# A change to a kernel

A Trainium2 kernel in raw Bass. Each change is traced through the code before it is run; then its result is given, and at the end why.

## The inputs

The reference program's inputs, by name, type and shape:

~~~text
x: float32 [4, 512, 256]
cond_1024: float32 [4, 256]
ctx_1024: float32 [4, 1601, 256]
L0_xcond_w_ada: float32 [256, 2304]
L0_xcond_b_ada: float32 [2304]
L0_xcond_w_qkv: float32 [256, 768]
L0_xcond_b_qkv: float32 [768]
L0_xcond_w_so: float32 [256, 256]
L0_xcond_b_so: float32 [256]
L0_xcond_w_q: float32 [256, 256]
L0_xcond_b_q: float32 [256]
L0_xcond_w_kv: float32 [256, 512]
L0_xcond_b_kv: float32 [512]
L0_xcond_w_co: float32 [256, 256]
L0_xcond_b_co: float32 [256]
L0_xcond_w_m1: float32 [256, 2048]
L0_xcond_b_m1: float32 [2048]
L0_xcond_w_m2: float32 [1024, 256]
L0_xcond_b_m2: float32 [256]
~~~

## The kernel

This version passes the check below. Parts that the changes do not touch are left out, as marked.

~~~python
from contextlib import ExitStack
import concourse.bass as bass
from concourse import mybir
F32 = mybir.dt.float32
BF16 = mybir.dt.bfloat16
ALU = mybir.AluOpType
ACT = mybir.ActivationFunctionType
AX_X = mybir.AxisListType.X
P = 128
HEADS = 16
HD = 16
TOPK = 16
SHIFT = 64
COMBO = 6
PARTS = 3
KROWS = COMBO * HD
BROWS = KROWS + PARTS
LOWEST = -3.4028234663852886e38
BIG = 2.0 ** 100
EPS = 1e-6
def build(nc, x, cond, ctx, w_ada, b_ada, w_qkv, b_qkv, w_so, b_so, w_q, b_q, w_kv, b_kv,
          w_co, b_co, w_m1, b_m1, w_m2, b_m2, out):
    B, L, C = x.shape
    LC = ctx.shape[1]
    HID = w_m2.shape[0]
    KC = C // P
    NT = L // P
    NK = -(-LC // P)
    KLAST = LC - (NK - 1) * P
    U = B * HEADS
# ... lines 31 to 34 left out
    with ExitStack() as top:
# ... lines 36 to 39 left out
        def sbuf(stack, name, shape, dt=F32):
            return stack.enter_context(nc.sbuf_tensor(unique(name), shape, dt))
        def psum(stack, name, shape, dt=F32):
            return stack.enter_context(nc.psum_tensor(unique(name), shape, dt))
# ... lines 44 to 47 left out
        def set_to_one(eng):
            for s in fresh:
                eng.sem_inc(s, 1)
            fresh.clear()
        def at(count):
            return count + 1
        s_held = top.enter_context(nc.semaphore("s_held"))
        qs_d = nc.dram_tensor("qs_d", [PARTS, U * HD, L], BF16)
        ks_d = nc.dram_tensor("ks_d", [PARTS, U * HD, L], BF16)
        vs_d = nc.dram_tensor("vs_d", [U, P, NT * HD], F32)
        qc_d = nc.dram_tensor("qc_d", [PARTS, U * HD, L], BF16)
        kc_d = nc.dram_tensor("kc_d", [PARTS, U * HD, LC], BF16)
        vc_d = nc.dram_tensor("vc_d", [U, P, NK * HD], F32)
        os_d = nc.dram_tensor("os_d", [2, U * HD, L], F32)
        oc_d = nc.dram_tensor("oc_d", [2, U * HD, L], F32)
        xs = sbuf(top, "xs", [P, B, NT, C])
        ident = sbuf(top, "ident", [P, P])
        identb = sbuf(top, "identb", [P, P], BF16)
# ... lines 66 to 70 left out
        with ExitStack() as s:
# ... lines 72 to 82 left out
            s_x, s_w, s_e, s_d, s_slb = (sem(s, n) for n in ("s_x", "s_w", "s_e", "s_d", "s_slb"))
# ... lines 84 to 87 left out
            def _(sp):
# ... lines 89 to 103 left out
            def _(pool):
# ... lines 105 to 111 left out
                nc.gpsimd.tensor_copy(identb[:, :], ident[:, :]).then_inc(s_id, 1)
                nc.gpsimd.tensor_scalar(negbig[:, :], ident[:, :], -BIG, None, ALU.mult).then_inc(s_id, 1)
            @block.scalar
            def _(act):
                act.wait_ge(s_w, at(16 * (KC + 3)))
                nc.scalar.activation(e[:, :, :], condT[:, :, :], ACT.Exp, scale=-1.0).then_inc(s_e, 1)
            @block.vector
            def _(dve):
                nc.vector.memset(ones[:, :], 1.0).then_inc(s_one, 1)
                dve.wait_ge(s_e, at(1))
                nc.vector.tensor_scalar(d[:, :, :], e[:, :, :], 1.0, None, ALU.add).then_inc(s_d, 1)
# ... lines 123 to 133 left out
                for b in range(B):
                    nc.vector.tensor_tensor(modT[:, :, b], psM[:, 0:NMOD, b], bac[:, :], ALU.add).then_inc(s_mc, 1)
                dve.wait_ge(s_mc, at(B))
                for part in (1, 4, 7):
                    m = modT[:, part * KC:(part + 1) * KC, :]
                    nc.vector.tensor_scalar(m, m, 1.0, None, ALU.add).then_inc(s_mc, 1)
# ... lines 140 to 143 left out
            def _(pe):
# ... lines 145 to 173 left out
        def norm_vector(dve, t, b, added=None, adds=NT):
            for w in range(NT):
                if added is not None:
                    dve.wait_ge(added, at(adds * b + w + 1))
                    dve.sem_inc(s_held, 1)
                nc.vector.bn_stats(t["st"][:, w, :], xs[:, b, w, :]).then_inc(t["stats"], 1)
            for w in range(NT):
                dve.wait_ge(t["stats"], at(NT * b + w + 1))
                dve.sem_inc(s_held, 1)
# ... lines 183 to 188 left out
        def norm_pool(pool, t, b):
            pool.wait_ge(t["aggr"], at(NT * (b + 1)))
            pool.wait_ge(t["xnorm"], at(NT * b))
            pool.sem_inc(s_held, 1)
            nc.gpsimd.tensor_scalar(t["ve"][:, :], t["mv"][:, :, 1], EPS, None, ALU.add).then_inc(t["var"], 1)
# ... lines 194 to 209 left out
        def split_buffers(s):
            t = {"psP": [psum(s, f"psP{k}", [P, L]) for k in range(2)],
                 "T": [sbuf(s, f"T{k}", [P, L]) for k in range(2)],
                 "R": [sbuf(s, f"R{k}", [P, L]) for k in range(2)],
                 "Pt": [sbuf(s, f"Pt{k}", [P, PARTS, L], BF16) for k in range(2)]}
# ... lines 215 to 228 left out
        def split_vector(dve, t, b, J, j, n):
# ... lines 230 to 232 left out
            dve.wait_ge(t["parted"][j % 2], at(16 * PARTS * (J // 2 * b + j // 2)))
# ... lines 234 to 243 left out
        def split_sync(sp, t, b, J, j, n, dram, chunk, c0):
            sp.wait_ge(t["part3"], at(J * b + j + 1))
            sp.sem_inc(s_held, 1)
            for a in range(PARTS):
# ... lines 248 to 262 left out
        def add_vector(dve, t, b, J, j, w, which):
# ... lines 264 to 269 left out
            nc.vector.tensor_tensor(xt, xt, t["tmp"][j % 2][:, :], ALU.add).then_inc(t["added"], 1)
# ... lines 271 to 281 left out
        with ExitStack() as s:
# ... lines 283 to 294 left out
            def _(sp):
# ... lines 296 to 299 left out
                with sp.Fori(0, B) as b:
# ... lines 301 to 305 left out
                for k in range(2):
                    sp.wait_ge(f["parted"][k], at(16 * PARTS * B * J // 2))
                sp.wait_ge(s_vd, at(16 * B))
            @block.gpsimd
            def _(pool):
                with pool.Fori(0, B) as b:
# ... lines 312 to 315 left out
            def _(dve):
# ... lines 317 to 319 left out
                with dve.Fori(0, B) as b:
# ... lines 321 to 324 left out
            def _(act):
                act.wait_ge(s_bs, at(2))
                with act.Fori(0, B) as b:
# ... lines 328 to 331 left out
                    for w in range(NT):
                        act.wait_ge(s_v, at(NT * b + w + 1))
                        nc.scalar.copy(vh[:, :, w, :], head_major(psV[w % 2][:, 0:C])).then_inc(s_vc, 1)
            @block.tensor
            def _(pe):
                pe.wait_ge(s_w, at(48))
                with pe.Fori(0, B) as b:
# ... lines 339 to 350 left out
        with ExitStack() as s:
# ... lines 352 to 355 left out
            cs = sbuf(s, "cs", [P, NK, C])
            cT = sbuf(s, "cT", [P, KC, NK * P])
            vh = sbuf(s, "vh", [P, HEADS, NK, HD])
# ... lines 359 to 362 left out
            GT = 512 // P
            NG = -(-NK // GT)
            J = KC * NG
            gw = [min(GT * P, LC - g * GT * P) for g in range(NG)]
            rows = [min(P, LC - kt * P) for kt in range(NK)]
            block = s.enter_context(nc.Block())
            @block.sync
            def _(sp):
# ... lines 371 to 374 left out
                with sp.Fori(0, B) as b:
                    sp.wait_ge(s_turned, at(KC * NG * b))
                    cb = ctx[bass.ds(b, 1), :, :].rearrange("o r c -> (o r) c")
                    sp.dma_start(cs[:, 0:NK - 1, :],
                                 cb[0:(NK - 1) * P, :].rearrange("(t p) c -> p t c", p=P)).then_inc(s_c, 16)
                    sp.dma_start(cs[0:KLAST, NK - 1, :], cb[(NK - 1) * P:LC, :]).then_inc(s_c, 16)
                    for j in range(J):
                        split_sync(sp, f, b, J, j, gw[j // KC], kc_d, j % KC, (j // KC) * GT * P)
                    sp.wait_ge(s_vc, at(NK * (b + 1)))
                    sp.dma_start(vc_d[bass.ds(b * HEADS, HEADS), :, :].rearrange("h p n -> p h n"),
                                 vh[:, :, :, :].rearrange("p h w d -> p h (w d)")).then_inc(s_vd, 16)
                for k in range(2):
                    sp.wait_ge(f["parted"][k], at(16 * PARTS * B * J // 2))
                sp.wait_ge(s_vd, at(16 * B))
            @block.gpsimd
            def _(pool):
                nc.gpsimd.memset(vh[KLAST // 32 * 32:P, :, NK - 1, :], 0.0).then_inc(s_z, 1)
                pool.wait_ge(s_z, at(1))
                with pool.Fori(0, B) as b:
# ... lines 394 to 396 left out
            def _(dve):
                with dve.Fori(0, B) as b:
                    dve.wait_ge(s_v, at(NK * b))
# ... lines 400 to 407 left out
            def _(act):
                act.wait_ge(s_w, at(48))
                act.wait_ge(s_z, at(1))
                with act.Fori(0, B) as b:
# ... lines 412 to 414 left out
                    for kt in range(NK):
                        act.wait_ge(s_v, at(NK * b + kt + 1))
                        nc.scalar.copy(vh[0:rows[kt], :, kt, :],
                                       head_major(psV[kt % 2][0:rows[kt], 0:C])).then_inc(s_vc, 1)
            @block.tensor
            def _(pe):
                pe.wait_ge(s_w, at(48))
                with pe.Fori(0, B) as b:
                    pe.wait_ge(s_c, at(32 * (b + 1)))
                    for g in range(NG):
                        for k in range(KC):
                            pe.wait_ge(s_ct, at(J * b if g == 0 else J * b + KC * (g - 1) + k + 1))
                            for kt in range(g * GT, min(NK, (g + 1) * GT)):
                                r = rows[kt]
                                tr = nc.tensor.transpose(psX[k][:, (kt - g * GT) * P:(kt - g * GT) * P + r],
                                                         cs[0:r, kt, k * P:(k + 1) * P], ident[0:r, 0:r])
                            tr.then_inc(s_turned, 1)
# ... lines 432 to 436 left out
                    for kt in range(NK):
                        r = rows[kt]
                        pe.wait_ge(s_vc, at(NK * b if kt < 2 else NK * b + kt - 1))
                        nc.tensor.matmul(psV[kt % 2][0:r, 0:C], ones[0:1, 0:r], bv[:, :], start=True, stop=False)
                        for k in range(KC):
                            mm = nc.tensor.matmul(psV[kt % 2][0:r, 0:C], cT[:, k, kt * P:kt * P + r],
# ... lines 443 to 446 left out
        def parts_of_minus(pool, s_chain, n0, m, nm, r1, mp):
            for n in range(5):
                pool.wait_ge(s_chain, at(n0 + n))
                if n == 0:
                    pool.sem_inc(s_held, 1)
                    ins = nc.gpsimd.tensor_scalar(nm, m, -1.0, None, ALU.mult)
                elif n == 1:
                    pool.sem_inc(s_held, 1)
                    ins = nc.gpsimd.tensor_copy(mp[0], nm)
                elif n == 2:
                    ins = nc.gpsimd.tensor_tensor(r1, nm, mp[0], ALU.subtract)
                elif n == 3:
                    pool.sem_inc(s_held, 1)
                    ins = nc.gpsimd.tensor_copy(mp[1], r1)
                else:
                    ins = nc.gpsimd.tensor_tensor(mp[2], r1, mp[1], ALU.subtract)
                ins.then_inc(s_chain, 1)
        def set_ones(dve, s_set, Ks, VOs, beside_v):
            for K in Ks:
                nc.vector.memset(K[KROWS:P, :], 1.0).then_inc(s_set, 1)
            for VO in VOs:
                nc.vector.memset(VO, 0.0).then_inc(s_set, 1)
            dve.wait_ge(s_set, at(len(Ks) + len(VOs)))
            for v in beside_v:
                nc.vector.memset(v, 1.0).then_inc(s_set, 1)
        with ExitStack() as s:
            G = 4
            NG = U // G
            LOADS = 2 * COMBO + 1
            Q = [sbuf(s, f"Q{y}", [P, G * L], BF16) for y in range(2)]
            K = [sbuf(s, f"K{y}", [P, G * L], BF16) for y in range(2)]
            V = [sbuf(s, f"V{y}", [P, G, NT * HD]) for y in range(2)]
            VO = [sbuf(s, f"VO{y}", [P, G * NT, 4 * HD]) for y in range(2)]
# ... lines 480 to 482 left out
            nm = sbuf(s, "nm", [P, G * NT])
            r1 = sbuf(s, "r1", [P, G * NT])
            mp = [sbuf(s, f"mp{y}", [P, G * NT, PARTS], BF16) for y in range(2)]
            psS = [psum(s, f"psS{y}", [P, L]) for y in range(2)]
            psT = psum(s, "psT", [P, G * L], BF16)
            psB = [psum(s, f"psB{y}", [P, L]) for y in range(2)]
# ... lines 489 to 491 left out
            (s_set, s_vo, s_sc, s_mx, s_chain, s_mt, s_qb, s_b, s_e, s_pv, s_ol) = (
                sem(s, n) for n in ("s_set", "s_vo", "s_sc", "s_mx", "s_chain", "s_mt", "s_qb", "s_b", "s_e",
                                    "s_pv", "s_ol"))
            block = s.enter_context(nc.Block())
            def groups(eng, body):
                with eng.Fori(0, NG // 2 - 1) as i:
# ... lines 498 to 502 left out
            def _(sp):
                set_to_one(sp)
                def load(g, y):
                    for c in range(COMBO):
                        sp.dma_start(Q[y][c * HD:(c + 1) * HD, :].rearrange("d (u l) -> d u l", l=L),
                                     qs_d[QPART[c], bass.ds(g * (G * HD), G * HD), :]
                                     .rearrange("(u d) l -> d u l", d=HD)).then_inc(s_ld[y], 16)
                        sp.dma_start(K[y][c * HD:(c + 1) * HD, :].rearrange("d (u l) -> d u l", l=L),
                                     ks_d[KPART[c], bass.ds(g * (G * HD), G * HD), :]
                                     .rearrange("(u d) l -> d u l", d=HD)).then_inc(s_ld[y], 16)
                    sp.dma_start(V[y][:, :, :], vs_d[bass.ds(g * G, G), :, :].rearrange("u p n -> p u n")
                                 ).then_inc(s_ld[y], 16)
                def body(g, y, more):
                    for r in range(G // 2):
                        n = g * 2 + r
                        sp.wait_ge(s_ol, at(n + 1))
                        sp.sem_inc(s_held, 1)
# ... lines 520 to 524 left out
                with sp.Fori(0, NG // 2 - 1) as i:
# ... lines 526 to 534 left out
            def _(pool):
                def front(g, i, y):
                    pool.wait_ge(s_ld[y], at(16 * LOADS * (i + 1)))
                    pool.sem_inc(s_held, 1)
                    for r in range(2):
                        vo = VO[y][:, :, :].rearrange("p (u w) n -> p u w n", w=NT)[:, r:G:2, :, r * HD:(r + 1) * HD]
                        v = V[y][:, r:G:2, :].rearrange("p u (w d) -> p u w d", d=HD)
                        nc.gpsimd.tensor_copy(vo, v).then_inc(s_vo, 1)
                    pool.wait_ge(s_mx, at(G * (g + 1)))
                    parts_of_minus(pool, s_chain, 5 * g, mx[y][:, :], nm[:, :], r1[:, :],
                                   [mp[y][:, :, a] for a in range(PARTS)])
                pool.wait_ge(s_set, at(8))
                front(0, 0, 0)
                with pool.Fori(0, NG // 2 - 1) as i:
                    front(2 * i + 1, i, 1)
                    front(2 * i + 2, i + 1, 0)
                front(NG - 1, NG // 2 - 1, 1)
            @block.vector
            def _(dve):
                beside_v = [(VO[y][:, :, :].rearrange("p (u w) n -> p u w n", w=NT)[:, r:G:2, :, :], 2 + r)
                            for y in range(2) for r in range(2)]
                set_ones(dve, s_set, K, [VO[y][:, :, :] for y in range(2)],
                         [v[:, :, :, c * HD:(c + 1) * HD] for v, c in beside_v])
                def front(g, y):
                    for j in range(G):
                        dve.wait_ge(s_sc, at(G * g + j + 1))
                        nc.vector.tensor_reduce(mx[y][:, j * NT:(j + 1) * NT],
                                                psS[j % 2][:, :].rearrange("p (w k) -> p w k", k=P),
                                                AX_X, ALU.max).then_inc(s_mx, 1)
                front(0, 0)
                with dve.Fori(0, NG // 2 - 1) as i:
                    front(2 * i + 1, 1)
                    dve.wait_ge(s_chain, at(5 * (2 * i + 1)))
                    front(2 * i + 2, 0)
                    dve.wait_ge(s_chain, at(5 * (2 * i + 2)))
                front(NG - 1, 1)
            @block.scalar
            def _(act):
                def body(g, y, more):
                    act.wait_ge(s_mt, at(g + 1))
                    nc.scalar.copy(Q[y][KROWS:BROWS, :], psT[0:PARTS, :]).then_inc(s_qb, 1)
                    for j in range(G):
                        n = g * G + j
                        act.wait_ge(s_pv, at(G * g if j < 2 else n - 1))
                        act.wait_ge(s_b, at(n + 1))
                        nc.scalar.activation(W[:, j % 2, :], psB[j % 2][:, :], ACT.Exp).then_inc(s_e, 1)
                        if j % 2:
                            r = j // 2
                            act.wait_ge(s_pv, at(n + 1))
                            act.wait_ge(s_st[r], at(32 * g))
                            nc.scalar.copy(OL[r][:, :], psO[r][0:4 * HD, :]).then_inc(s_ol, 1)
                groups(act, body)
            @block.tensor
            def _(pe):
                def scores(g, i, y, j):
                    if j == 0:
                        pe.wait_ge(s_ld[y], at(16 * LOADS * (i + 1)))
                    pe.wait_ge(s_mx, at(G * g if j < 2 else G * g + j - 1))
                    for w in range(NT):
                        c = slice(j * L + w * P, j * L + (w + 1) * P)
                        mm = nc.tensor.matmul(psS[j % 2][:, w * P:(w + 1) * P], Q[y][0:KROWS, c], K[y][0:KROWS, c],
                                              start=True, stop=True)
                    mm.then_inc(s_sc, 1)
                def maxima(g, y):
                    pe.wait_ge(s_chain, at(5 * (g + 1)))
                    for w in range(G * NT):
                        tr = nc.tensor.transpose(psT[0:PARTS, w * P:(w + 1) * P], mp[y][:, w, :], identb[:, :])
                    tr.then_inc(s_mt, 1)
                def shifted(g, y, j):
                    if j == 0:
                        pe.wait_ge(s_qb, at(g + 1))
                    n = g * G + j
                    pe.wait_ge(s_e, at(G * g if j < 2 else n - 1))
                    for w in range(NT):
                        c = slice(j * L + w * P, j * L + (w + 1) * P)
                        mm = nc.tensor.matmul(psB[j % 2][:, w * P:(w + 1) * P], K[y][0:BROWS, c], Q[y][0:BROWS, c],
                                              start=True, stop=True)
                    mm.then_inc(s_b, 1)
                def product(g, y, j):
                    n = g * G + j
                    if j == 0:
                        pe.wait_ge(s_vo, at(2 * (g + 1)))
                    if j % 2 == 0:
                        pe.wait_ge(s_ol, at(2 * g))
                    pe.wait_ge(s_e, at(n + 1))
                    for w in range(NT):
                        mm = nc.tensor.matmul(psO[j // 2][0:4 * HD, w * P:(w + 1) * P], VO[y][:, j * NT + w, :],
                                              W[:, j % 2, w * P:(w + 1) * P],
                                              start=(j % 2 == 0 and w == 0), stop=(j % 2 == 1 and w == NT - 1),
                                              skip_group_check=True)
                    mm.then_inc(s_pv, 1)
                def body(g, i, y, more):
                    for j in range(G):
                        if more:
                            scores(g + 1, i, 1 - y, j)
                        if j == 0:
                            continue
                        if j == 1:
                            maxima(g, y)
                        shifted(g, y, j - 1)
                        if j >= 2:
                            product(g, y, j - 2)
                    shifted(g, y, G - 1)
                    product(g, y, G - 2)
                    product(g, y, G - 1)
                pe.wait_ge(s_set, at(8))
                for j in range(G):
                    scores(0, 0, 0, j)
                with pe.Fori(0, NG // 2 - 1) as i:
                    body(2 * i, i, 0, True)
                    body(2 * i + 1, i + 1, 1, True)
                body(NG - 2, NG // 2 - 1, 0, True)
                body(NG - 1, None, 1, False)
        def cross_attention():
# ... lines 649 to 654 stand in the diff
                K = [sbuf(s, f"K{k}", [P, LC], BF16) for k in range(NS)]
                V = [sbuf(s, f"V{k}", [P, NK, HD]) for k in range(NS)]
# ... lines 657 to 678 stand in the diff
                    return range(w * NK // NT, (w + 1) * NK // NT)
# ... lines 680 to 688 stand in the diff
                def _(sp):
                    set_to_one(sp)
                    def load(u, k):
                        for c in range(COMBO):
                            sp.dma_start(K[k][c * HD:(c + 1) * HD, :],
                                         kc_d[KPART[c], bass.ds(u * HD, HD), :]).then_inc(s_ld[k], 16)
                        for c in range(COMBO):
                            sp.dma_start(Q[k][c * HD:(c + 1) * HD, :],
                                         qc_d[QPART[c], bass.ds(u * HD, HD), :]).then_inc(s_ld[k], 16)
                        sp.dma_start(V[k][:, :, :], vc_d[bass.ds(u, 1), :, :].rearrange("o p n -> p (o n)")
                                     .rearrange("p (t d) -> p t d", d=HD)).then_inc(s_ld[k], 16)
                    def store(n, y):
                        sp.wait_ge(s_ol, at(n + 1))
                        sp.sem_inc(s_held, 1)
# ... lines 703 to 815 stand in the diff
                    def scores(u, w, k, i):
                        if w == 0:
                            pe.wait_ge(s_ld[k], at(16 * LOADS * (i + 1)))
                        pe.wait_ge(s_ev, at(NT * u + w))
                        for c in range(0, LC, 512):
                            n = min(512, LC - c)
# ... lines 822 to 831 stand in the diff
                                                  negbig[:, :], start=False, stop=True,
                                                  skip_group_check=True)
                        mm.then_inc(s_b, 1)
                    def product(u, k, kt):
                        r, m = k % 2, rows[kt]
                        pe.wait_ge(s_e, at(NK * u + kt + 1))
# ... lines 838 to 876 stand in the diff
            f = split_buffers(s)
            a = add_buffers(s)
            wso = sbuf(s, "wso", [P, KC, C])
            bso = sbuf(s, "bso", [1, C])
            wq = sbuf(s, "wq", [P, KC, C])
            bq = sbuf(s, "bq", [P, KC])
            bqs = sbuf(s, "bqs", [P, KC])
            oU = sbuf(s, "oU", [P, KC, L])
            oL = sbuf(s, "oL", [P, KC, L])
            oR = sbuf(s, "oR", [P, KC, L])
            oT = sbuf(s, "oT", [P, KC, L])
            s_w, s_bs, s_oT, s_norm = (sem(s, n) for n in ("s_w", "s_bs", "s_oT", "s_norm"))
            J = KC
            block = s.enter_context(nc.Block())
            @block.sync
            def _(sp):
                set_to_one(sp)
                sp.dma_start(wso[:, :, :], w_so.rearrange("(k p) n -> p k n", p=P)).then_inc(s_w, 16)
                sp.dma_start(bso[:, :], row(b_so)).then_inc(s_w, 16)
                sp.dma_start(wq[:, :, :], w_q.rearrange("(k p) n -> p k n", p=P)).then_inc(s_w, 16)
                sp.dma_start(bq[:, :], column(b_q), allow_slow_non_contiguous=True).then_inc(s_w, 16)
                with sp.Fori(0, B) as b:
                    sp.wait_ge(s_norm, at(2 * b))
                    for z, dst in enumerate((oU, oL)):
                        sp.dma_start(dst[:, :, :], os_d[z, bass.ds(b * C, C), :].rearrange("(k p) l -> p k l", p=P)
# ... lines 902 to 904 left out
                for k in range(2):
                    sp.wait_ge(f["parted"][k], at(16 * PARTS * B * J // 2))
            @block.gpsimd
            def _(pool):
                with pool.Fori(0, B) as b:
# ... lines 910 to 913 left out
            def _(dve):
                dve.wait_ge(s_w, at(64))
                nc.vector.tensor_scalar(bqs[:, :], bq[:, :], QSCALE, None, ALU.mult).then_inc(s_bs, 1)
                with dve.Fori(0, B) as b:
# ... lines 918 to 924 left out
            def _(act):
                act.wait_ge(s_bs, at(1))
                with act.Fori(0, B) as b:
# ... lines 928 to 931 left out
            def _(pe):
                pe.wait_ge(s_w, at(64))
                with pe.Fori(0, B) as b:
# ... lines 935 to 944 left out
        with ExitStack() as s:
# ... lines 946 to 970 left out
            def _(sp):
# ... lines 972 to 978 left out
                with sp.Fori(0, B) as b:
# ... lines 980 to 993 left out
            def _(pool):
                with pool.Fori(0, B) as b:
                    norm_pool(pool, t, b)
            @block.vector
            def _(dve):
                dve.wait_ge(s_w, at(96))
                nc.vector.tensor_scalar(nbm1[:, :], bm1[:, 0:HC], -1.0, None, ALU.mult).then_inc(s_bs, 1)
                with dve.Fori(0, B) as b:
# ... lines 1002 to 1006 left out
                    for j in range(HC):
                        n = HC * b + j
                        dve.wait_ge(s_ex, at(n + 1))
                        nc.vector.tensor_scalar(D[:, :], E[j % 2][:, :], 1.0, None, ALU.add).then_inc(s_ch, 1)
# ... lines 1011 to 1013 left out
                        nc.vector.scalar_tensor_tensor(out=SA[:, :], in0=psA[j % 2][:, :], scalar=bm1[:, j:j + 1],
                                                       in1=R[:, :], op0=ALU.add, op1=ALU.mult).then_inc(s_ch, 1)
                        dve.wait_ge(s_ch, at(3 * n + 3))
                        nc.vector.scalar_tensor_tensor(out=uT[:, j, :], in0=psU[j % 2][:, :],
                                                       scalar=bm1[:, HC + j:HC + j + 1], in1=SA[:, :],
                                                       op0=ALU.add, op1=ALU.mult).then_inc(s_gl, 1)
# ... lines 1020 to 1022 left out
            def _(act):
                act.wait_ge(s_bs, at(1))
                with act.Fori(0, B) as b:
# ... lines 1026 to 1033 left out
            def _(pe):
                pe.wait_ge(s_w, at(96))
                with pe.Fori(0, B) as b:
# ... lines 1037 to 1072 left out
~~~

## The check

Each version is built for the chip and then run in the instruction-level simulator with its race detector on. The run must end, and the outputs must be finite and agree with the reference within bounds. A version can fail by a data race, a semaphore race, a deadlock, NaN or inf, wrong values, a read of memory that it has not written, or a refusal by the build. The simulator fills memory that was never written with NaN and refuses most reads of bytes that still belong to an earlier tile.

## Change 1, to the kernel above

~~~diff
--- before.py
+++ after.py
@@ -649,6 +649,13 @@
             NS = 4
             LOADS = 2 * COMBO + 1
             NW = 3
+            NCH = 20
+            RUN = -(-LC // NCH)
+            LCE = LC + LC % 2
+            CROWS = KROWS + 1 + PARTS
+            OWN = NT - 1
+            FT = 6
+            RT = 5
             rows = [min(P, LC - kt * P) for kt in range(NK)]
             with ExitStack() as s:
                 Q = [sbuf(s, f"Q{k}", [P, L], BF16) for k in range(NS)]
@@ -657,22 +664,29 @@
                 VO = [sbuf(s, f"VO{k}", [P, NK, 4 * HD]) for k in range(NS)]
                 W = sbuf(s, "W", [P, NW, L])
                 OL = [sbuf(s, f"OL{y}", [4 * HD, L]) for y in range(2)]
-                tops = [sbuf(s, f"tops{r}", [P, NT, TOPK]) for r in range(2)]
+                cand = sbuf(s, "cand", [P, NCH, 8])
+                cand2 = sbuf(s, "cand2", [P, NCH, 8])
+                reach = sbuf(s, "reach", [P, NCH, 8])
+                top8 = [sbuf(s, f"top8_{r}", [P, NT, 8]) for r in range(2)]
+                next8 = [sbuf(s, f"next8_{r}", [P, NT, 8]) for r in range(2)]
+                cnt = [sbuf(s, f"cnt{r}", [P, NT, 2]) for r in range(2)]
+                most = sbuf(s, "most", [1, 1], mybir.dt.int32)
+                redo8 = sbuf(s, "redo8", [P, 8])
                 nm = sbuf(s, "nm", [P, NT])
                 r1 = sbuf(s, "r1", [P, NT])
-                mp = [sbuf(s, f"mp{r}", [P, NT, PARTS], BF16) for r in range(2)]
-                S = [sbuf(s, f"S{w}", [P, LC]) for w in range(NT)]
-                M = [sbuf(s, f"M{w}", [P, LC]) for w in range(2)]
-                N = [[sbuf(s, f"N{r}_{w}", [P, LC], BF16) for w in range(NT)] for r in range(2)]
+                mp = [sbuf(s, f"mp{r}", [P, NT, 1 + PARTS], BF16) for r in range(2)]
+                S = [[sbuf(s, f"S{r}_{w}", [P, LCE]) for w in range(NT)] for r in range(2)]
+                M = sbuf(s, "M", [P, LC])
+                N = [[sbuf(s, f"N{r}_{w}", [P, LCE], BF16) for w in range(NT)] for r in range(2)]
                 psS = psum(s, "psS", [P, 4 * 512])
                 psT = psum(s, "psT", [P, 1024], BF16)
                 psB = [psum(s, f"psB{k}", [P, 512]) for k in range(2)]
                 psO = psum(s, "psO", [P, 512])
                 s_ld = [sem(s, f"s_ld{k}") for k in range(NS)]
                 s_st = [sem(s, f"s_st{y}") for y in range(2)]
-                (s_set, s_vo, s_sc, s_ev, s_pick, s_top, s_mark, s_chain, s_mt, s_qb, s_b, s_e, s_pv,
+                (s_set, s_vo, s_sc, s_ev, s_pick, s_own, s_top, s_most, s_ok, s_redo, s_chain, s_mt, s_qb, s_b, s_e, s_pv,
                  s_ol) = (sem(s, n) for n in (
-                     "s_set", "s_vo", "s_sc", "s_ev", "s_pick", "s_top", "s_mark", "s_chain", "s_mt",
+                     "s_set", "s_vo", "s_sc", "s_ev", "s_pick", "s_own", "s_top", "s_most", "s_ok", "s_redo", "s_chain", "s_mt",
                      "s_qb", "s_b", "s_e", "s_pv", "s_ol"))
                 block = s.enter_context(nc.Block())
                 def quarter(w):
@@ -680,9 +694,9 @@
                 def steps(eng, step):
                     with eng.Fori(0, U // NS - 1) as i:
                         for k in range(NS):
-                            step(NS * i + k, k, i, True)
+                            step(NS * i + k, k, i, NS)
                     for k in range(NS):
-                        step(U - NS + k, k, U // NS - 1, k < NS - 1)
+                        step(U - NS + k, k, U // NS - 1, NS - 1 - k)
                 def after(k, i, n):
                     return (k + n) % NS, i + (k + n) // NS
                 @block.sync
@@ -703,113 +717,168 @@
                         for z in range(2):
                             sp.dma_start(oc_d[z, bass.ds(n * 2 * HD, 2 * HD), :],
                                          OL[y][z * 2 * HD:(z + 1) * 2 * HD, :]).then_inc(s_st[y], 16)
-                    def step(u, k, i, last):
+                    def step(u, k, i, left):
                         sp.wait_ge(s_pv, at(NK * (u + 1)))
                         sp.sem_inc(s_held, 1)
-                        if not last:
+                        if left == NS:
                             load(u + NS, k)
                         if k % 2:
                             store(2 * i + k // 2, k // 2)
                     for k in range(NS):
                         load(k, k)
-                    with sp.Fori(0, U // NS - 1) as i:
-                        for k in range(NS):
-                            step(NS * i + k, k, i, False)
-                    for k in range(NS):
-                        step(U - NS + k, k, U // NS - 1, True)
+                    steps(sp, step)
                     for y in range(2):
                         sp.wait_ge(s_st[y], at(32 * PAIRS // 2))
                 @block.gpsimd
                 def _(pool):
-                    def front(u, k, i):
-                        r = k % 2
+                    def marks(u, r, w):
+                        pool.wait_ge(s_top, at(FT * (NT * u + w) + 4))
+                        pool.sem_inc(s_held, 1)
+                        nc.gpsimd.tensor_scalar(N[r][w][:, :], S[r][w][:, :], next8[r][:, w, 7:8], None,
+                                                ALU.is_lt).then_inc(s_pick, 1)
+                    def values(u, k, i):
                         pool.wait_ge(s_ld[k], at(16 * LOADS * (i + 1)))
                         pool.sem_inc(s_held, 1)
-                        nc.gpsimd.tensor_copy(VO[k][:, :, r * HD:(r + 1) * HD], V[k][:, :, :]).then_inc(s_vo, 1)
-                        for w in range(NT):
-                            if w == NT - 1:
-                                pool.wait_ge(s_top, at(3 * (NT * u + w) + 1))
-                                parts_of_minus(pool, s_chain, 5 * u, tops[r][:, :, 0], nm[:, :], r1[:, :],
-                                               [mp[r][:, :, a] for a in range(PARTS)])
-                            pool.wait_ge(s_mark, at(NT * u + w + 1))
-                            pool.sem_inc(s_held, 1)
-                            nc.gpsimd.tensor_scalar(N[r][w][:, :], M[w % 2][:, :], LOWEST, None,
-                                                    ALU.is_gt).then_inc(s_pick, 1)
-                    pool.wait_ge(s_set, at(3 * NS))
-                    front(0, 0, 0)
-                    front(1, 1, 0)
+                        nc.gpsimd.tensor_copy(VO[k][:, :, k % 2 * HD:(k % 2 + 1) * HD], V[k][:, :, :]
+                                              ).then_inc(s_vo, 1)
+                    def front(u, k):
+                        r = k % 2
+                        for w in range(OWN - 1):
+                            marks(u, r, w)
+                        pool.wait_ge(s_top, at(FT * NT * (u + 1)))
+                        pool.sem_inc(s_held, 1)
+                        nc.gpsimd.tensor_tensor(mp[r][:, :, 0], cnt[r][:, :, 0], cnt[r][:, :, 1], ALU.add
+                                                ).then_inc(s_chain, 1)
+                        parts_of_minus(pool, s_chain, 6 * u + 1, top8[r][:, :, 0], nm[:, :], r1[:, :],
+                                       [mp[r][:, :, 1 + a] for a in range(PARTS)])
+                        marks(u, r, OWN - 1)
+                    pool.wait_ge(s_set, at(4 * NS + 2 * NT))
+                    for k in range(2):
+                        values(k, k, 0)
+                        front(k, k)
                     with pool.Fori(0, U // NS - 1) as i:
                         for k in range(NS):
-                            pool.wait_ge(s_pv, at(NK * (NS * i + k + 1)))
+                            k2, i2 = after(k, i, 2)
+                            values(NS * i + k + 2, k2, i2)
+                            pool.wait_ge(s_b, at(NK * (NS * i + k + 1)))
                             pool.sem_inc(s_held, 1)
-                            k2, i2 = after(k, i, 2)
-                            front(NS * i + k + 2, k2, i2)
+                            front(NS * i + k + 2, k2)
                     for k in range(NS - 2):
-                        pool.wait_ge(s_pv, at(NK * (U - NS + k + 1)))
-                        front(U - NS + k + 2, k + 2, U // NS - 1)
+                        values(U - NS + k + 2, k + 2, U // NS - 1)
+                        pool.wait_ge(s_b, at(NK * (U - NS + k + 1)))
+                        front(U - NS + k + 2, k + 2)
                 @block.vector
                 def _(dve):
                     set_ones(dve, s_set, K, [VO[k][:, :, :] for k in range(NS)],
                              [VO[k][:, :, (2 + k % 2) * HD:(3 + k % 2) * HD] for k in range(NS)])
-                    def front(u, r):
+                    for k in range(NS):
+                        nc.vector.memset(K[k][KROWS:KROWS + 1, :], 0.0).then_inc(s_set, 1)
+                    for r in range(2):
                         for w in range(NT):
-                            a, b = tops[r][:, w, 0:8], tops[r][:, w, 8:16]
-                            n = NT * u + w
-                            dve.wait_ge(s_ev, at(n + 1))
+                            nc.vector.memset(S[r][w][:, LC - 1:LCE], LOWEST).then_inc(s_set, 1)
+                    def front(u, r, w, first):
+                        n = NT * u + w
+                        dve.wait_ge(s_ev, at(n + 1))
+                        dve.sem_inc(s_held, 1)
+                        for c in range(NCH):
+                            run = nc.vector.max(cand[:, c, :], S[r][w][:, c * RUN:min(LC, (c + 1) * RUN)])
+                        run.then_inc(s_top, 1)
+                        a, b = top8[r][:, w, :], next8[r][:, w, :]
+                        flat, flat2 = (t[:, :, :].rearrange("p c e -> p (c e)") for t in (cand, cand2))
+                        dve.wait_ge(s_top, at(FT * n + 1))
+                        dve.sem_inc(s_held, 1)
+                        nc.vector.max(a, flat).then_inc(s_top, 1)
+                        dve.wait_ge(s_top, at(FT * n + 2))
+                        dve.sem_inc(s_held, 1)
+                        nc.vector.match_replace(flat2, a, flat, LOWEST).then_inc(s_top, 1)
+                        dve.wait_ge(s_top, at(FT * n + 3))
+                        dve.sem_inc(s_held, 1)
+                        nc.vector.max(b, flat2).then_inc(s_top, 1)
+                        if w == OWN and not first:
+                            dve.wait_ge(s_b, at(NK * (u - 1)))
                             dve.sem_inc(s_held, 1)
-                            nc.vector.max(a, S[w][:, :]).then_inc(s_top, 1)
-                            dve.wait_ge(s_pick, at(NT * u if w < 2 else n - 1))
-                            dve.wait_ge(s_top, at(3 * n + 1))
-                            dve.sem_inc(s_held, 1)
-                            nc.vector.match_replace(M[w % 2][:, :], a, S[w][:, :], LOWEST).then_inc(s_top, 1)
-                            dve.wait_ge(s_top, at(3 * n + 2))
-                            dve.sem_inc(s_held, 1)
-                            nc.vector.max(b, M[w % 2][:, :]).then_inc(s_top, 1)
-                            dve.wait_ge(s_top, at(3 * n + 3))
-                            dve.sem_inc(s_held, 1)
-                            nc.vector.match_replace(M[w % 2][:, :], b, M[w % 2][:, :], LOWEST).then_inc(s_mark, 1)
-                    front(0, 0)
-                    with dve.Fori(0, U // 2 - 1) as i:
-                        front(2 * i + 1, 1)
-                        dve.wait_ge(s_chain, at(5 * (2 * i + 1)))
-                        front(2 * i + 2, 0)
-                        dve.wait_ge(s_chain, at(5 * (2 * i + 2)))
-                    front(U - 1, 1)
+                        dve.wait_ge(s_top, at(FT * n + 4))
+                        dve.sem_inc(s_held, 1)
+                        nc.vector.tensor_scalar(reach[:, :, :], cand[:, :, :], b[:, 7:8], 0.0, ALU.is_ge, ALU.add,
+                                                accum_out=cnt[r][:, w, 0:1]).then_inc(s_top, 1)
+                        nc.vector.tensor_scalar(reach[:, :, 7], cand[:, :, 7], b[:, 7:8], 0.0, ALU.is_ge, ALU.add,
+                                                accum_out=cnt[r][:, w, 1:2]).then_inc(s_top, 1)
+                        if w == OWN:
+                            nc.vector.tensor_scalar(N[r][w][:, :], S[r][w][:, :], b[:, 7:8], None,
+                                                    ALU.is_lt).then_inc(s_own, 1)
+                    def marks_anew(u, r):
+                        for w in range(NT):
+                            for n in range(RT):
+                                if w or n:
+                                    dve.wait_ge(s_redo, at(RT * (NT * u + w) + n))
+                                    dve.sem_inc(s_held, 1)
+                                src = S[r][w][:, 0:LC] if n < 2 else M[:, :]
+                                if n == 4:
+                                    ins = nc.vector.tensor_scalar(N[r][w][:, 0:LC], M[:, :], LOWEST, None, ALU.is_gt)
+                                elif n % 2 == 0:
+                                    ins = nc.vector.max(redo8[:, :], src)
+                                else:
+                                    ins = nc.vector.match_replace(M[:, :], redo8[:, :], src, LOWEST)
+                                ins.then_inc(s_redo, 1)
+                    def check(u, k):
+                        dve.wait_ge(s_qb, at(u + 1))
+                        nc.vector.tensor_reduce(most[:, :], Q[k][KROWS:KROWS + 1, :], AX_X, ALU.max
+                                                ).then_inc(s_most, 1)
+                        dve.wait_ge(s_pick, at(OWN * (u + 1)))
+                        dve.wait_ge(s_own, at(u + 1))
+                        dve.wait_ge(s_most, at(u + 1))
+                        dve.sem_inc(s_held, 1)
+                        largest = dve.value_load(most[0:1, 0:1])
+                        with dve.If(largest != TOPK):
+                            marks_anew(u, k % 2)
+                        with dve.Else():
+                            dve.sem_inc(s_redo, RT * NT)
+                        dve.wait_ge(s_redo, at(RT * NT * (u + 1)))
+                        dve.sem_inc(s_ok, 1)
+                    def step(u, k, i, left):
+                        for w in range(2):
+                            if left:
+                                front(u + 1, (k + 1) % 2, w, False)
+                        check(u, k)
+                        for w in range(2, NT):
+                            if left:
+                                front(u + 1, (k + 1) % 2, w, False)
+                    for w in range(NT):
+                        front(0, 0, w, True)
+                    steps(dve, step)
                 @block.scalar
                 def _(act):
-                    def copy_scores(u, w):
+                    def copy_scores(u, r, w):
                         act.wait_ge(s_sc, at(NT * u + w + 1))
-                        nc.scalar.copy(S[w][:, :], psS[:, 0:LC]).then_inc(s_ev, 1)
-                    def next_copy(u, w):
-                        act.wait_ge(s_top, at(3 * (NT * u + w) + 2))
-                        copy_scores(u + 1, w)
+                        nc.scalar.copy(S[r][w][:, 0:LC], psS[:, 0:LC]).then_inc(s_ev, 1)
                     def exps(u, tiles):
                         for kt in tiles:
                             act.wait_ge(s_pv, at(NK * u if kt < NW else NK * u + kt - NW + 1))
                             act.wait_ge(s_b, at(NK * u + kt + 1))
                             nc.scalar.activation(W[0:rows[kt], kt % NW, :], psB[kt % 2][0:rows[kt], :],
                                                  ACT.Exp).then_inc(s_e, 1)
-                    def step(u, k, i, more):
-                        if more:
-                            next_copy(u, 0)
-                            next_copy(u, 1)
+                    def rows_into_q(u, k):
                         act.wait_ge(s_mt, at(u + 1))
-                        nc.scalar.copy(Q[k][KROWS:BROWS, :], psT[0:PARTS, 0:L]).then_inc(s_qb, 1)
-                        exps(u, quarter(0))
-                        if more:
-                            next_copy(u, 2)
-                        exps(u, quarter(1))
-                        if more:
-                            next_copy(u, 3)
-                        exps(u, quarter(2))
-                        exps(u, quarter(3))
+                        nc.scalar.copy(Q[k][KROWS:CROWS, :], psT[0:1 + PARTS, 0:L]).then_inc(s_qb, 1)
+                    def step(u, k, i, left):
+                        for w in range(NT):
+                            exps(u, quarter(w))
+                            if left >= 2:
+                                if w == 0:
+                                    act.wait_ge(s_ok, at(u + 1))
+                                copy_scores(u + 2, k % 2, w)
+                            if w == 1 and left:
+                                rows_into_q(u + 1, (k + 1) % NS)
                         if k % 2:
                             y = k // 2
                             act.wait_ge(s_pv, at(NK * (u + 1)))
                             act.wait_ge(s_st[y], at(32 * i))
                             nc.scalar.copy(OL[y][:, :], psO[0:4 * HD, :]).then_inc(s_ol, 1)
-                    for w in range(NT):
-                        copy_scores(0, w)
+                    act.wait_ge(s_set, at(4 * NS + 2 * NT))
+                    for u in range(2):
+                        for w in range(NT):
+                            copy_scores(u, u, w)
+                    rows_into_q(0, 0)
                     steps(act, step)
                 @block.tensor
                 def _(pe):
@@ -822,10 +891,16 @@
                             mm = nc.tensor.matmul(psS[:, c:c + n], Q[k][0:KROWS, w * P:(w + 1) * P],
                                                   K[k][0:KROWS, c:c + n], start=True, stop=True)
                         mm.then_inc(s_sc, 1)
+                    def maxima(u, r):
+                        pe.wait_ge(s_chain, at(6 * (u + 1)))
+                        for w in range(NT):
+                            tr = nc.tensor.transpose(psT[0:1 + PARTS, w * P:(w + 1) * P], mp[r][:, w, :],
+                                                     identb[:, :])
+                        tr.then_inc(s_mt, 1)
                     def shifted(u, k, kt):
                         r, m = k % 2, rows[kt]
                         pe.wait_ge(s_e, at(NK * u if kt < 2 else NK * u + kt - 1))
-                        nc.tensor.matmul(psB[kt % 2][0:m, :], K[k][0:BROWS, kt * P:kt * P + m], Q[k][0:BROWS, :],
+                        nc.tensor.matmul(psB[kt % 2][0:m, :], K[k][0:CROWS, kt * P:kt * P + m], Q[k][0:CROWS, :],
                                          start=True, stop=True)
                         for w in range(NT):
                             mm = nc.tensor.matmul(psB[kt % 2][0:m, w * P:(w + 1) * P], N[r][w][:, kt * P:kt * P + m],
@@ -838,39 +913,30 @@
                         nc.tensor.matmul(psO[0:4 * HD, :], VO[k][0:m, kt, :], W[0:m, kt % NW, :],
                                          start=(r == 0 and kt == 0), stop=(r == 1 and kt == NK - 1),
                                          skip_group_check=True).then_inc(s_pv, 1)
-                    def step(u, k, i, more):
-                        k1, i1 = after(k, i, 1)
-                        def back(w):
-                            for kt in quarter(w):
-                                shifted(u, k, kt)
-                                if kt == 1:
-                                    pe.wait_ge(s_vo, at(u + 1))
-                                    if k % 2 == 0:
-                                        pe.wait_ge(s_ol, at(2 * i + k // 2))
-                                if kt >= 1:
-                                    product(u, k, kt - 1)
-                        if more:
-                            scores(u + 1, 0, k1, i1)
-                            scores(u + 1, 1, k1, i1)
-                        pe.wait_ge(s_chain, at(5 * (u + 1)))
+                    def back(u, k, i, w):
+                        for kt in quarter(w):
+                            shifted(u, k, kt)
+                            if kt == 1:
+                                pe.wait_ge(s_vo, at(u + 1))
+                                if k % 2 == 0:
+                                    pe.wait_ge(s_ol, at(2 * i + k // 2))
+                            if kt >= 1:
+                                product(u, k, kt - 1)
+                    def step(u, k, i, left):
+                        k2, i2 = after(k, i, 2)
+                        pe.wait_ge(s_ok, at(u + 1))
                         for w in range(NT):
-                            tr = nc.tensor.transpose(psT[0:PARTS, w * P:(w + 1) * P], mp[k % 2][:, w, :],
-                                                     identb[:, :])
-                        tr.then_inc(s_mt, 1)
-                        pe.wait_ge(s_pick, at(NT * (u + 1)))
-                        pe.wait_ge(s_qb, at(u + 1))
-                        back(0)
-                        if more:
-                            scores(u + 1, 2, k1, i1)
-                        back(1)
-                        if more:
-                            scores(u + 1, 3, k1, i1)
-                        back(2)
-                        back(3)
+                            back(u, k, i, w)
+                            if left >= 2:
+                                scores(u + 2, w, k2, i2)
+                            if w == 1 and left:
+                                maxima(u + 1, (k + 1) % 2)
                         product(u, k, NK - 1)
-                    pe.wait_ge(s_set, at(3 * NS))
-                    for w in range(NT):
-                        scores(0, w, 0, 0)
+                    pe.wait_ge(s_set, at(4 * NS + 2 * NT))
+                    for u in range(2):
+                        for w in range(NT):
+                            scores(u, w, u, 0)
+                    maxima(0, 0)
                     steps(pe, step)
         with ExitStack() as s:
             t = norm_buffers(s)
~~~

### Trace

**1. The diff in order.**
- Constants: `NCH`, `RUN`, `LCE`, `CROWS` (96+1+3 = 100), `OWN` = 3, `FT` = 6, `RT` = 5.
- Buffers: `cand`, `cand2`, `reach`, `top8`, `next8`, `cnt`, `most`, `redo8` are new. `mp` gains a column, `S` is doubled by parity, one `M` goes.
- Semaphores: `s_own`, `s_most`, `s_ok`, `s_redo` are new, and `s_mark` goes.
- `steps` passes `left` (4 in the loop, then 3, 2, 1, 0).
- Sync: loads when `left == NS`.
- Pool: `values`, `front` and `marks`; waits move from `s_pv` to `s_b`.
- Vector: candidate search, counting, `check` with a branch.
- Scalar: copies run two units ahead and write four rows into `Q`.
- PE: scores run two units ahead, `maxima` one ahead, and `s_ok` gates each unit.

**2. Space and shapes.** `psS` is four banks, `psT` one, `psB` two and `psO` one: eight, unchanged. The SBUF growth is about 12·LC bytes plus small tiles. If LC needs the fourth `psS` bank (LC above 1536), the last run keeps at least 58 columns, so `max` has its eight values.

**3. Setup count.** `set_ones` gives 4 + 4 + 4 = 12. The `K` row memsets add 4 and the `S` memsets 8, so 24 = `4 * NS + 2 * NT`, which Pool, Scalar and PE all await. Does zeroing `K[k][KROWS:KROWS + 1, :]` collide with the earlier 1.0? `set_ones` already waited for 8, which covers it. Loads touch rows 0 to 95 only. The `S` memset at `LC - 1:LCE` precedes `copy_scores`, since Scalar waits for 24; the padding column thus holds LOWEST before any mark reads it.

**4. Is the selection exact?** `b[:, 7:8]` is the 16th largest candidate, duplicates counted, because `match_replace` removes eight occurrences first. `cnt` column 0 counts candidates at or above it, never below 16. Column 1 counts runs whose eighth candidate reaches it. The sum is 16 only when nothing tied at the cut and no run can hide a ninth value. It is at most 180, which bf16 holds exactly. Any larger sum makes `largest != TOPK` and the exact redo runs. N is 1 for unpicked on both paths, as before.

**5. The count row.** `mp` column 0 becomes row 96 of `Q`, and columns 1 to 3 become rows 97 to 99. `K` row 96 is zero and rows 97 to 99 are ones, so the count adds 0 to `psB`. `tensor_reduce` reads row 96 after `s_qb`, writes int32 `most`, and `value_load` follows the `s_most` wait. The start partitions, 96 and 0, are quadrant starts.

**6. Chain count.** One add plus five gives 6 per unit. `parts_of_minus` starts at `6 * u + 1`, so its first wait needs the add; `maxima` waits for `6 * (u + 1)`. The add waits for `FT * NT * (u + 1)`, so all of `cnt` is written.

**7. First trips, for deadlock.**
- Scalar copies units 0 and 1 into separate `S`. Vector does unit 0 (`s_top` = 24), then unit 1 w = 0, 1, then `check(0)`.
- Pool marks w 0 and 1, runs the chain to 6, marks w 2 (`s_pick` = 3). PE's `maxima(0)` and Scalar's `rows_into_q(0, 0)` complete `s_qb` = 1, so `check(0)` passes and `s_ok` = 1.
- Pool's `front(1, 1)` needs `s_top` 48, from Vector's w = 2, 3 after that check; the own mark there waits for `s_b` 0.
- PE's step 0 runs quarter 0, then `scores(2, 0)` at `s_ev` 8, already met. `scores(2, 1)` needs 9, which Scalar supplies after `s_ok` 1. `maxima(1)` needs chain 12, which needs no further PE work. No cycle closes.

**8. A middle trip, unit u.** Pool's `values(u+2)` now precedes its `s_b` wait. Could it overwrite `VO` still read by unit u-2's product? Its `s_ld` load was issued only after Sync saw `s_pv` at `NK * (u - 1)`, exactly the end of u-2. Pool's N writes for u+2 wait for `s_b` of unit u; the last shifted matmul there increments it, and the Trainium skill's TensorE page says matmuls complete in program order. The own mark for u waits for `NK * (u - 1)`, the end of u-2.

**9. S and the statistics.** Scalar overwrites `S` for u+2 after `s_ok` u+1, and `check` awaited `s_pick`, `s_own` and any redo. Vector reaches u+2's `top8`, `next8` and `cnt` only after `check(u)`, whose `s_qb` wait implies the chain of u and whose `s_pick` wait implies the marks. `psT` is rewritten by `maxima(u+1)` only after `s_ok`, hence after `s_qb` of u.

**10. The branch.** The redo path gives 4 × 5 = 20 increments; the other gives `sem_inc(s_redo, RT * NT)` = 20. Within the redo each instruction waits for its predecessor, and its N writes follow `s_pick` and `s_own`. Both paths meet `RT * NT * (u + 1)`.

**11. Same-engine overlaps on Vector.** Two remain without a wait. The second counting `tensor_scalar` writes `reach[:, :, 7]` straight after the first wrote all of `reach`. The next `front` rewrites `cand` while the counts that read it were not awaited. Are these ordered? The Trainium skill's VectorE page says the next operation does not start until the pipeline empties, though that does not make a read after a write safe. Neither case reads a late write: one is write after write to scratch nobody reads, the other write after read. The next `reach` write follows `FT * n + 1` of the next tile, beyond all six increments. Each true read after write (`cand`, `a`, `flat2`, `b`) has its own wait. `set_ones` does place a wait between two overlapping memsets, so whether the detector insists on one stays a residual doubt.

**12. The tail.** At `left` 3, 2, 1, 0 for units U-4 to U-1: `scores(u + 2)` and copies stop after U-3, `maxima` and Vector's next unit after U-2. Pool's tail covers U-2 and U-1. Sync loads only at 4 and still stores on odd k. Counts agree.

**13. Weighing.** No certain fault was found. The riskiest new accesses are the early `values` write, closed by `pool.wait_ge(s_ld[k], at(16 * LOADS * (i + 1)))`, and the unwaited `reach` pair, which rests on Vector's order. The forecast is a pass, with a data race on `reach` or `cand` as the likeliest alternative.

Verdict before the run: it passes the check (chance of passing: 66 in 100).

### Result

The version failed with a data race.

~~~text
RaceCondition: Single-core race (core 0)
WRITE(reach) without proper synchronization with prior op WRITE(reach) which is DVE instruction #490, but this WRITE is only synchronized with DVE instructions through #489.
Prior Instruction I-3650 : DVE TensorScalarPtr out=[dt.float32@reach_set:[[160, 128], [1, 160]], dt.float32@cnt0_set:[[8, 128], [1, 1]]] in=[dt.float32@cand_set:[[160, 128], [1, 160]], dt.float32@next8_0_set+7:[[32, 128], [1, 1]], 0] op0=AluOpType.is_ge reverse0=False op1=AluOpType.add reverse1=False apply_transpose=False is_tensor_scalar_addr=False is_scalar_tensor_tensor=False is_tensor_tensor_scan=False negate_second_output=False  update:S[s_top]++1
Current Instruction I-3651 : DVE TensorScalarPtr out=[dt.float32@reach_set+7:[[160, 128], [8, 20]], dt.float32@cnt0_set+1:[[8, 128], [1, 1]]] in=[dt.float32@cand_set+7:[[160, 128], [8, 20]], dt.float32@next8_0_set+7:[[32, 128], [1, 1]], 0] op0=AluOpType.is_ge reverse0=False op1=AluOpType.add reverse1=False apply_transpose=False is_tensor_scalar_addr=False is_scalar_tensor_tensor=False is_tensor_tensor_scan=False negate_second_output=False  update:S[s_top]++1
~~~

## Trying a fix

Step 11 found this pair and left it open. I-3651 writes `reach[:, :, 7]` after I-3650 (DVE #490) wrote all of `reach`; its last wait covers only #489. The repair needs a wait for `FT * n + 5`; the unawaited `cand` rewrite gets one for `FT * n`.

~~~diff
--- before.py
+++ after.py
@@ -779,4 +779,5 @@
                     def front(u, r, w, first):
                         n = NT * u + w
+                        dve.wait_ge(s_top, at(FT * n))
                         dve.wait_ge(s_ev, at(n + 1))
                         dve.sem_inc(s_held, 1)
@@ -802,4 +803,6 @@
                         nc.vector.tensor_scalar(reach[:, :, :], cand[:, :, :], b[:, 7:8], 0.0, ALU.is_ge, ALU.add,
                                                 accum_out=cnt[r][:, w, 0:1]).then_inc(s_top, 1)
+                        dve.wait_ge(s_top, at(FT * n + 5))
+                        dve.sem_inc(s_held, 1)
                         nc.vector.tensor_scalar(reach[:, :, 7], cand[:, :, 7], b[:, 7:8], 0.0, ALU.is_ge, ALU.add,
                                                 accum_out=cnt[r][:, w, 1:2]).then_inc(s_top, 1)
~~~

The first count is the fifth `s_top` increment of its tile, so the new wait covers the whole write of `reach` before column 7 is rewritten. The wait for `FT * n` covers both counts before `cand` changes. Both waits are met by earlier Vector instructions and Sync's `set_to_one`, so neither can deadlock, and no count changes. The risk is a second fault, in the branch, the redo or the early Pool and PE work, which the first stop hid. Chance of passing: 77 in 100.

The patched version passed the check.

The run confirms that the ordered `reach` writes satisfy the check, though not on a chip. The patch cures the reported race; the outputs never depended on it. It gives up the unwaited issue of the second count and of the next tile's candidate search. The first hunk, for `cand`, was not tested alone and may be more order than needed. "no count changes" is false for `s_held`, which gains one increment per tile; no printed line waits on it.

## Why change 1 failed

The rule comes from the message: queue order on the Vector engine does not order two overlapping writes for the check; a wait or an explicit drain must. Before the change each `match_replace` that rewrote `M[w % 2]` in place followed a wait for the instruction before it. No instruction reads `reach`, and the results used lie in separate columns of `cnt`, so either landing order gives the same output. Whether the `cand` overwrite could harm a chip stays open.

The trace in hindsight. Step 11 visited the exact pair but leaned on the VectorE page's statement that the next operation waits for the pipeline to empty. It kept that page's warning about a read after a write, but left out its other qualification: a next operation that is not held starts earlier. It also treated "scratch nobody reads" as an answer. That settles harm on a chip, but the check looks for unordered overlapping writes.

The printed code hinted at this demand: `set_ones` waits between the memset of `VO` and the overlapping memset of part of it, on one engine. Step 11 noticed this and called it residual doubt.

Its second suspicion, `cand` rewritten before the counts were awaited, was, except where `check` runs in between, a pair with no wait in between that covers the counts. The patched version adds one, but no run shows that the check requires it. Step 13 did rank the `reach` and `cand` pairs as the likeliest alternative to a pass.

To carry over. When a change adds instructions on the Vector engine, compare what each one writes with every earlier read or write on that engine, and what it reads with every earlier write. On any overlap within one Block require a semaphore wait or an explicit drain that covers the earlier access, read or write, even where the two are not adjacent and, for two writes, even in scratch that nothing reads. Judge harm on the chip as a separate question.
